# Graph neighbour aggregation followed by a top-2 routed expert feed-forward layer

A Trainium2 kernel in raw Bass, and a series of changes to it. Each change is traced through the code, then its result is given.

The first phase goes through 32 tiles of 128 tokens: Pool loads adjacency, DVE transposes it into `at`, PE multiplies it with the projected features held as fp16 high and low parts, and DVE and ACT apply the residual, normalisation and top-2 routing. Pool then scatters each token's row, once per chosen expert, into the DRAM tensor `rows`, where expert `e` owns `ROOM` rows from `e * ROOM`; the pad rows come from `first_pads`, `spare_pads` and `write_pads`. DVE turns the expert counts into a table `tab` of blocks, and the second phase streams blocks of 128 rows through `load_block`, two expert matmuls with Gelu between them, and an accumulating store. The first eight blocks are fixed as the first block of experts 0 to 7, and the later ones come from `tab`. Every engine runs its own instruction stream, and named semaphores with counted waits order the streams and the DMAs.

## The inputs

The reference program's inputs, by name, type and shape:

~~~text
x: float32 [4096, 256]
adj: float32 [4096, 4096]
L0_gnn_W: float32 [256, 256]
L0_gnn_b: float32 [256]
L0_ffn_Wr: float32 [256, 16]
L0_ffn_br: float32 [16]
L0_ffn_W1: float32 [16, 256, 512]
L0_ffn_b1: float32 [16, 512]
L0_ffn_W2: float32 [16, 512, 256]
L0_ffn_b2: float32 [16, 256]
~~~

## The kernel

This version passes the check below. Parts that the changes do not touch are left out, as marked.

~~~python
from contextlib import ExitStack
import numpy as np
import concourse.bass as bass
from concourse import mybir
ALU = mybir.AluOpType
ACT = mybir.ActivationFunctionType
AX_X = mybir.AxisListType.X
F32 = mybir.dt.float32
F16 = mybir.dt.float16
I32 = mybir.dt.int32
U32 = mybir.dt.uint32
P = 128
N = 4096
D = 256
E = 16
H = 512
TOPK = 2
T = N // P
DC = D // P
HC = H // P
CH = 4
CW = N // CH
JC = CW // P
AB = 4
DEPTH = 2
LAG = 6
XR = 4
SG = 2.0 ** 8
QUEUE = ((0, 1), (2, 3))
PADS = ((0, 2), (2, 4), (4, 6), (6, 8), (8, 16))
TURN = 2
Q = 4
PQ = P // Q
RUN = 4
WE = 2 * (DC * H + HC * D)
EARLY = E // 2
G = 2 * CH
GRAPH = 4
XC = CH
XT = T // XC
HW = D + 2
EPS = 1e-5
CAP = N
BLOCKS = N * TOPK // P + E - 1
U = 8
ROUNDS = (BLOCKS + U - 1) // U
LATE = 4
ROOM = CAP + P
PLACES = E * ROOM + P
RW = 272
SX = 2.0 ** 11
SY = 2.0 ** 9
SW = 2.0 ** 8
SH = 2.0 ** 6
def build(nc, x, adj, gnn_W, gnn_b, Wr, br, W1, b1, W2, b2, out):
    ctx = ExitStack()
    def sb(name, shape, dt):
        return ctx.enter_context(nc.sbuf_tensor(name, shape, dt))
    def sem(name):
        return ctx.enter_context(nc.semaphore(name))
    rows = nc.dram_tensor("rows", (PLACES, RW), F32, kind="Internal").ap()
# ... lines 62 to 66 left out
    yh, yl = yparts[:, :, 0:HW], yparts[:, :, HW:HW + D]
    def w_at(e, which, part):
        return e * WE + (2 * which + part) * DC * H
    abuf = sb("abuf", [P, AB * Q * CW], F16)
# ... lines 71 to 114 left out
    dif8 = sb("dif8", [P, XT], F32)
    minus = sb("minus", [P, T], F32)
    shift0 = sb("shift0", [P, T], F32)
    pooled = sb("pooled", [P, D], F32)
    x1 = orows[:, 0, :]
    xfT = orows[:, 1, :]
    parts = [feat[:, k, :, 0:D].bitcast(F16).rearrange("p k (v d) -> p v k d", v=2) for k in range(2)]
    rowinfo = feat[:, :, :, D:D + 2]
    pad_at = sb("pad_at", [1, E], I32)
    pad_least = sb("pad_least", [1, E], F32)
    warm = sb("warm", [P, 1], F32)
    base = [orows[:, 7 - k, :] for k in range(2)]
    deg = sb("deg", [P, 2], F32)
    bst = sb("bst", [P, 6], F32)
    mv = sb("mv", [P, 2], F32)
    vr = sb("vr", [P, 2], F32)
    bs = sb("bs", [P, 2], F32)
    lg = sb("lg", [P, E], F32)
    ex2 = sb("ex2", [P, 1], F32)
# ... lines 134 to 154 left out
    banks = [ctx.enter_context(nc.psum_tensor(f"bank{i}", [P, 512], F32)) for i in range(8)]
# ... lines 156 to 165 left out
    S = {}
    def ev(name):
        if name not in S:
            S[name] = sem(name)
        return S[name]
    def after(eng, name, t):
        eng.wait_ge(ev(name), t + 1)
    def passed(eng):
        eng.sem_inc(ev("passed"), 1)
    CONSTANTS = 16
    base_out = [sem(f"base_out{k}") for k in range(2)]
    x_in = [sem(f"x_in{c}") for c in range(XC)]
    a_in = [sem(f"a_in{k}") for k in range(AB)]
    w_in = [sem(f"w_in{k}") for k in range(2)]
    w_late = [sem(f"w_late{k}") for k in range(2)]
    listed = [sem(f"listed{c}") for c in range(2)]
    padded = [sem(f"padded{k}") for k in range(len(PADS))]
    xg_in = [sem(f"xg_in{c}") for c in range(U)]
    added = [sem(f"added{k}") for k in range(2)]
    def after_added(eng, q, r):
        n = q * (U // 2) + r // 2
        eng.wait_ge(added[r % 2], (n + 1) * 16)
    def landed(eng, sems, q, r):
        eng.wait_ge(sems[r], (q + 1) * 16)
# ... lines 190 to 192 left out
    def load_adj(eng, i, k, b):
        eng.dma_start(arrived[b * PQ:(b + 1) * PQ, k % AB, :, :],
                      adj_v[bass.ds(pair(i, k), 1), k % 2, b, :, :, :].rearrange("n i a c -> i (n a) c"))\
           .then_inc(a_in[k % AB], 16)
    def load_x(eng, c, b):
        eng.dma_start(xin[b * PQ:(b + 1) * PQ, c * XT:(c + 1) * XT, :].rearrange("p (n h) d -> p n (h d)", h=2),
                      x_v[b][:, c * XT // 2:(c + 1) * XT // 2, :]).then_inc(x_in[c], 16)
# ... lines 200 to 203 left out
    def tile(i, k):
        return i * RUN + k
    def pair(i, k):
        return i * (RUN // 2) + k // 2
    def chunk(k, c, ahead):
        return k + (c + ahead) // CH, (c + ahead) % CH
    def over_tiles(eng, step):
        for k in range(RUN):
            step(0, k)
        with eng.Fori(1, T // RUN - 1) as i:
            for k in range(RUN):
                step(i, k)
        for k in range(RUN + DEPTH):
            step(T // RUN - 1, k)
    def is_(t, cond):
        return cond(t) if isinstance(t, int) else True
    def over_blocks(eng, step):
        for q in range(LATE):
            for r in range(U):
                step(q, r)
        with eng.Fori(LATE, ROUNDS - 1) as q:
            for r in range(U):
                step(q, r)
        for r in range(BLOCKS + 2 - U * (ROUNDS - 1)):
            step(ROUNDS - 1, r)
    def late(q, r):
        return (U * q + r) // 2 if isinstance(q, int) and r % 2 and U * q + r < 4 * (E - EARLY) else None
    def w_dram(e, which):
        return (W1, W2)[which][bass.ds(e, 1), :, :].rearrange("a (c p) n -> p (a c) n", p=P)
    def staged(slot, which):
        return wst[:, slot, :].rearrange("p (c n) -> p c n", c=(DC, HC)[which])
    def shift(q, r, k):
        return q + (r + k) // U, (r + k) % U
    def exists(q, r):
        return not isinstance(q, int) or 0 <= U * q + r < BLOCKS
    def blk(q, r):
        return q * U + r
    def fixed(q):
        return isinstance(q, int) and q == 0
    def is_block(at, q, r):
        return isinstance(at[0], int) and at == (q, r)
    def in_table(q, r):
        return blk(q, r) - U
    def write_pads(eng, which):
        eng.wait_ge(ev("counted_out"), 1)
        for e in range(*PADS[which]):
            at_place = eng.value_load(pad_at[0:1, e:e + 1], min_val=e * ROOM, max_val=e * ROOM + CAP)
            eng.dma_start(rows[bass.ds(at_place, P), :], pad[:, :]).then_inc(padded[which], 16)
    def after_pads(eng, which):
        first, end = PADS[which]
        eng.wait_ge(padded[which], 16 * (end - first))
    block = ctx.enter_context(nc.Block())
    @block.sync
    def _(sp):
        for b in QUEUE[0]:
            load_x(sp, 0, b)
        sp.dma_start(wg_arrival, gnn_W.rearrange("(c p) n -> p c n", p=P)).then_inc(ev("w_gnn_in"), 16)
        for b in QUEUE[0]:
            load_x(sp, 1, b)
        for dst, src in consts:
            sp.dma_start(dst, src).then_inc(ev("consts_in"), 16)
        for c in (2, 3):
            for b in QUEUE[0] + QUEUE[1]:
                load_x(sp, c, b)
        def store_base(i, k):
            after(sp, "base_made", tile(i, k))
            sp.dma_start(out_v[bass.ds(pair(i, k), 1), k % 2, :, :, :].rearrange("n a i d -> (n a) i d"), base[k % 2])\
              .then_inc(base_out[k % 2], 16)
        b1_v = b1.rearrange("(c e) h -> c (e h)", c=CH).unsqueeze(1)
        def load_b1(c):
            sp.wait_ge(ev("at_made"), (T - AB + c + 1) * CH)
            n = E * H // CH
            sp.dma_start(b1all[:, c * n:(c + 1) * n], b1_v[c].broadcast_to([P, n])).then_inc(ev("b1_in"), 16)
        def step(i, k):
            t = tile(i, k)
            if is_(t, lambda t: 2 <= t < T + 2):
                store_base(i, k - 2)
            if isinstance(t, int) and T - 2 <= t < T + 2:
                load_b1(t - T + 2)
            if isinstance(t, int) and t == 0:
                sp.wait_ge(ev("b2_cut"), 1)
                after(sp, "b2_zeros", 0)
                sp.dma_start(b2hl[E:2 * E, :], b2l).then_inc(ev("b2_in"), 16)
                after(sp, "pad_made", 0)
                sp.dma_start(rows[0:U * ROOM, :].rearrange("(e r) w -> r e w", r=ROOM)[0:P, :, :],
                             pad[:, :].unsqueeze(1).broadcast_to([P, U, RW])).then_inc(ev("first_pads"), 16)
            if k % 2 == 0 and is_(t, lambda t: t < T):
                which = k // 2
                if is_(i, lambda i: i >= 1):
                    sp.wait_ge(ev("w_cut"), i * 2 + which - 1)
                sp.dma_start(staged(which, which), w_dram(i, which)).then_inc(w_in[which], 16)
        over_tiles(sp, step)
        def load_block(q, r):
            if not isinstance(q, int) or q > 0:
                after_added(sp, q - 1, r)
            if fixed(q):
                row = r * ROOM
            else:
                passed(sp)
                row = sp.value_load(tab[0:1, bass.ds(in_table(q, r), 1)], min_val=0, max_val=PLACES - P)
            sp.dma_start(xg[r], rows[bass.ds(row, P), :]).then_inc(xg_in[r], 16)
        def load_late(j):
            sp.wait_ge(ev("w_cut"), 2 * EARLY + (j - 1 if j >= 2 else 0))
            sp.dma_start(staged(j % 2, j % 2), w_dram(EARLY + j // 2, j % 2)).then_inc(w_late[j % 2], 16)
        AHEAD = 4
        def bstep(q, r):
            if late(q, r) is not None and late(q, r) + 2 < 2 * (E - EARLY):
                load_late(late(q, r) + 2)
            nxt = shift(q, r, AHEAD)
            if fixed(q) and r < len(PADS) - 1:
                write_pads(sp, r)
            if is_block(nxt, 1, 0):
                after(sp, "table_made", 0)
                sp.wait_ge(ev("spare_pads"), 16)
                for which in range(len(PADS)):
                    after_pads(sp, which)
            if exists(*nxt):
                load_block(*nxt)
        load_late(0)
        load_late(1)
        for odd in (0, 1):
            sp.wait_ge(listed[odd], 16 * TOPK * T // 2)
        sp.wait_ge(ev("multiplied"), T * CH)
        for r in range(AHEAD):
            load_block(0, r)
        over_blocks(sp, bstep)
        for b in (BLOCKS - 2, BLOCKS - 1):
            after_added(sp, *divmod(b, U))
    @block.tensor
    def _(pe):
        def own_product(t):
            if is_(t, lambda t: t >= 1):
                after(pe, "own_copied", t - 1)
            pe.matmul(ps_Z[:, 0:D], gb_ones[:, :], gbm[:, :], start=True, stop=False)
            high, low = own_parts(t)
            pe.matmul(ps_Z[:, 0:D], id16[:, :], high, start=False, stop=False)
            pe.matmul(ps_Z[:, 0:D], id16[:, :], low, start=False, stop=True).then_inc(ev("own_made"), 1)
        def xf_T(s, odd):
            after(pe, "xf_made", s)
# ... lines 343 to 354 left out
        def rank(v, odd):
            after(pe, "mask_made", v)
            pe.matmul(ps_P[:, 0:E], before[:, :], msk[:, odd, :], start=False, stop=True, skip_group_check=True)\
              .then_inc(ev("ranked"), 1)
        def count(v, odd):
            after(pe, "place_read", v)
            pe.matmul(ps_P[:, 0:E], rest[:, :], msk[:, odd, :], start=False, stop=True, skip_group_check=True)\
              .then_inc(ev("counted"), 1)
        def own_parts(t):
            return [part.rearrange("p n d -> p (n d)")
                    for part in (yh[:, bass.ds(t, 1), 0:D], yl[:, bass.ds(t, 1), :])]
        def own_rows(t, odd):
            for part in own_parts(t):
                pe.matmul(ps_acc[odd][:, 0:D], id16[:, :], part, start=False, stop=False)
# ... lines 369 to 395 left out
        def first_tile():
            for n in range(T + LAG):
# ... lines 398 to 402 left out
                if j >= 0:
                    if j % JC == 0:
                        pe.wait_ge(ev("at_made"), j // JC + 1)
                    after(pe, "y_low", j)
                    neighbours(0, j)
# ... lines 408 to 412 left out
        def step(i, k):
            t, odd = tile(i, k), k % 2
            s, r = t - 1, t - 2
            has_t = is_(t, lambda t: 1 <= t < T)
            has_s = is_(s, lambda s: 0 <= s < T)
            has_r = is_(r, lambda r: 0 <= r < T)
            for g in range(G):
                c, half = divmod(g, 2)
                if has_t and not half:
                    pe.wait_ge(ev("at_made"), t * CH + c + 1)
                    if c == 0 and is_(t, lambda t: t >= 2):
                        after(pe, "pooled", t - 2)
                if has_t:
                    for j in range(g * JC // 2, (g + 1) * JC // 2):
                        neighbours(odd, j)
                if g == 0 and has_t:
                    own_rows(t, odd)
                    own_product(t)
                if g == 4 and has_r:
                    rank(r, odd)
                if g == 5 and has_s:
                    xf_T(s, 1 - odd)
                if g == 6 and has_r:
                    count(r, odd)
                if g == 7 and has_s:
                    logits(s)
        pe.wait_ge(ev("constants"), CONSTANTS)
        pe.wait_ge(ev("w_gnn_in"), 16)
        pe.matmul(ps_P[:, 0:E], ones16[:, :], firsts[:, :], start=True, stop=True)
        first_tile()
        over_tiles(pe, step)
        def tokens_T(q, r):
            landed(pe, xg_in, q, r)
            for c in range(2 * DC):
                mm = pe.transpose(q_x[r % 2][:, c * P:(c + 1) * P], xg16[r][:, c * P:(c + 1) * P], id16[:, :])
            mm.then_inc(ev("tokens_T"), 1)
        expert = {}
        def expert_of(q, r):
            if fixed(q):
                return r
            return pe.value_load(tab[0:1, bass.ds(in_table(q, r) + P, 1)], min_val=0, max_val=E - 1)
# ... lines 454 to 465 left out
                    n += 1
            mm.then_inc(ev("hidden"), 1)
        def hidden_T(q, r):
            after(pe, "gelued", blk(q, r))
            for c in range(HC):
                mm = pe.transpose(q_g[r % 2][:, c * P:(c + 1) * P], hg[r % 2][:, c * P:(c + 1) * P], id32[:, :])
            mm.then_inc(ev("hidden_T"), 1)
        def expert_out(q, r):
            e = expert[r] if r < U - 2 else expert_of(q, r)
            if is_block((q, r), 0, 0):
                after(pe, "table_made", 0)
                after(pe, "earlier_made", 0)
            after(pe, "low_cut", blk(q, r))
            if not isinstance(q, int) or blk(q, r) >= 2:
                after(pe, "weighted", blk(q, r) - 2)
            n = 0
            pe.matmul(q_o[r % 2][:, 0:D], sel[:, bass.ds(e, 1)].broadcast_to([P, P]), b2hl[:, :], start=True, stop=False)
            for c in range(HC):
                high, low = hh[:, r % 2, c * P:(c + 1) * P], hl[:, r % 2, c * P:(c + 1) * P]
                wh = wall[:, bass.ds(w_at(e, 1, 0) + c * D, D)]
                wl = wall[:, bass.ds(w_at(e, 1, 1) + c * D, D)]
                for a, w in ((high, wh), (high, wl), (low, wh)):
                    mm = pe.matmul(q_o[r % 2][:, 0:D], a, w, start=False, stop=n == 3 * HC - 1)
                    n += 1
            mm.then_inc(ev("expert_out"), 1)
        pe.wait_ge(ev("table_step"), 14)
        for k, c in enumerate((3, 4)):
            mm = pe.matmul(ps_R[0:1, k * P:(k + 1) * P], tbl[:, c:c + 1], id32[:, :], start=True, stop=True)
        mm.then_inc(ev("table_T"), 1)
        after(pe, "earlier_ready", 0)
        pe.matmul(ps_S[0:1, 0:P], tbl[:, 5:6], id32[:, :], start=True, stop=True).then_inc(ev("earlier_T"), 1)
        pe.wait_ge(ev("b2_in"), 16)
        pe.wait_ge(ev("sel_made"), 3)
        tokens_T(0, 0)
        def bstep(q, r):
            prev, prev2, nxt = shift(q, r, -1), shift(q, r, -2), shift(q, r, 1)
            if exists(q, r):
                hidden(q, r)
            if exists(*nxt):
                tokens_T(*nxt)
            if exists(*prev):
# ... lines 507 to 511 left out
    def _(act):
        def cut_high_weights(i, which):
            act.wait_ge(w_in[which], i * 16 + 16)
            n = DC * H
            act.activation(wall[:, bass.ds(w_at(i, which, 0), n)], wst[:, which, :], ACT.Copy, scale=SW)\
               .then_inc(ev("w_high"), 1)
        def copy_xf_T(r):
            after(act, "xf_T", r)
            if is_(r, lambda r: r >= 1):
                after(act, "logits", r - 1)
            act.activation(xfT, ps_X[:, 0:D], ACT.Copy).then_inc(ev("xf_T_copied"), 1)
        def copy_own(t):
            after(act, "own_made", t)
            if is_(t, lambda t: t >= 1):
                after(act, "pooled", t - 1)
            act.activation(qs, ps_Z[:, 0:D], ACT.Copy, scale=1.0 / SY).then_inc(ev("own_copied"), 1)
        def high_part(i, k):
# ... lines 529 to 532 left out
            act.activation(parts[k % 2][:, 0, :, :], xf_twice[k % 2], ACT.Copy)\
               .then_inc(ev("high_made"), 1)
        def place_numbers(i, k):
            r = tile(i, k)
            after(act, "place_sum", r)
            if is_(r, lambda r: r >= 2):
                act.wait_ge(listed[k % 2], pair(i, k) * 16 * TOPK)
            act.activation(posi[:, k % 2, :], posf[:, :], ACT.Copy).then_inc(ev("placed"), 1)
        def make_base(i, k):
# ... lines 542 to 547 left out
            after(act, "base_shift", r)
            act.activation(base[k % 2], x1, ACT.Identity, scale=bs[:, 0:1], bias=bs[:, 1:2]).then_inc(ev("base_made"), 1)
        def exps(v):
            after(act, "top_l", v)
            if is_(v, lambda v: v >= 1):
                after(act, "weight_put", v - 1)
            act.activation(ex2[:, :], p8[:, 0:1], ACT.Exp, scale=-1.0, bias=p8[:, 1:2]).then_inc(ev("exps_made"), 1)
# ... lines 555 to 561 left out
        def copy_x_T(n):
            after(act, "x_T", n)
            if n >= 2:
                after(act, "y_made", n - 2)
            act.activation(xnT[:, n % 2, :], ps_xT[n % 2][:, 0:D], ACT.Copy).then_inc(ev("x_T_copied"), 1)
        def high_y(n):
            after(act, "y_made", n)
            act.activation(yh[:, n, 0:D], ps_Y[n % 2][:, 0:D], ACT.Copy, scale=SY).then_inc(ev("y_high"), 1)
# ... lines 570 to 572 left out
        for n in range(T + 2):
# ... lines 574 to 579 left out
            if n == 2:
                act.wait_ge(ev("consts_in"), 16 * len(consts))
                act.activation(gbm[:, :], gb, ACT.Copy, scale=SG).then_inc(ev("gb_high"), 1)
        after(act, "b2_zeros", 0)
        act.activation(b2hl[0:E, :], b2s, ACT.Copy, scale=SW).then_inc(ev("b2_high"), 1)
        def step(i, k):
            t = tile(i, k)
            s, r = t - 1, t - 2
            has_s = is_(s, lambda s: 0 <= s < T)
            has_r = is_(r, lambda r: 0 <= r < T)
            if has_r:
                high_part(i, k - 2)
                exps(r)
            if is_(t, lambda t: t < T):
                copy_own(t)
            if has_s:
                make_base(i, k - 1)
            if has_r:
                place_numbers(i, k - 2)
            if has_s:
                copy_xf_T(s)
            if k % 2 == 1 and is_(t, lambda t: t < T):
                cut_high_weights(i, k // 2)
        over_tiles(act, step)
        act.activation(warm[:, :], mhalf[:, 0:1], ACT.Gelu).then_inc(ev("gelu_warm"), 1)
        write_pads(act, len(PADS) - 1)
        after(act, "x1_made", T - 1)
        act.wait_ge(ev("multiplied"), T * CH)
        def cut_high_late(j):
            act.wait_ge(w_late[j % 2], j // 2 * 16 + 16)
            n = DC * H
            a = w_at(EARLY + j // 2, j % 2, 0)
            act.activation(wall[:, a:a + n], wst[:, j % 2, :], ACT.Copy, scale=SW).then_inc(ev("w_high"), 1)
        def gelu(q, r):
            after(act, "biased", blk(q, r))
            act.activation(hg[r % 2], hg[r % 2], ACT.Gelu).then_inc(ev("gelued"), 1)
        def cut_high(q, r):
            after(act, "hidden_T", blk(q, r))
            if not isinstance(q, int) or blk(q, r) >= 2:
                after(act, "expert_out", blk(q, r) - 2)
            act.activation(hh[:, r % 2, :], q_g[r % 2][:, :], ACT.Copy, scale=SH).then_inc(ev("high_cut"), 1)
# ... lines 621 to 630 left out
    def _(dve):
        V = dve
        def stats_of(c, k):
            if k == 0:
                V.wait_ge(x_in[c], 16 * Q)
            V.bn_stats(st6[:, c, k, :], xin[:, c * XT + k, :]).then_inc(ev("bn"), 1)
        def stats(c):
# ... lines 638 to 640 left out
            V.tensor_tensor(mean[:, c * XT:(c + 1) * XT], m_e, m_o, ALU.add).then_inc(ev("mean_sum"), 1)
            V.tensor_tensor(dif8[:, :], m_e, m_o, ALU.subtract).then_inc(ev("dif"), 1)
            V.tensor_tensor(var8[:, c, :], v_e, v_o, ALU.add).then_inc(ev("var_sum"), 1)
            after(V, "mean_sum", c)
# ... lines 645 to 659 left out
        def transpose_chunk(i, k, c):
            n = tile(i, k) * CH + c
            V.wait_ge(a_in[k % AB], (tile(i, k) - k % AB) * (16 * Q // AB) + 16 * Q)
            if is_(n, lambda n: n >= CH):
                V.wait_ge(ev("multiplied"), n - CH + 1)
            V.transpose(at[:, c, :].bitcast(I32).rearrange("p (n a i) -> p a n i", a=Q, i=PQ),
                        arrived[:, k % AB, :, c * CW // CH:(c + 1) * CW // CH].bitcast(I32)
                        .rearrange("p a (n q) -> p a n q", q=PQ))\
             .then_inc(ev("at_made"), 1)
        def low_y(n):
            after(V, "y_high", n)
            V.scalar_tensor_tensor(out=yl[:, n, :], in0=ps_Y[n % 2][:, 0:D], scalar=SY, in1=yh[:, n, 0:D],
                                   op0=ALU.mult, op1=ALU.subtract).then_inc(ev("y_low"), 1)
        for k in range(XT):
            stats_of(0, k)
        stats(0)
        for c in range(XC):
# ... lines 677 to 687 left out
            if c == 0:
                after(V, "gb_high", 0)
                V.scalar_tensor_tensor(out=gbm[P // 2:P, :], in0=gb[P // 2:P, :], scalar=SG, in1=gbm[P // 2:P, :],
                                       op0=ALU.mult, op1=ALU.subtract).then_inc(ev("gb_cut"), 1)
        after(V, "b2_high", 0)
        V.scalar_tensor_tensor(out=b2l, in0=b2s, scalar=SW, in1=b2hl[0:E, :],
                               op0=ALU.mult, op1=ALU.subtract).then_inc(ev("b2_cut"), 1)
        def degree(s, odd):
            V.wait_ge(ev("multiplied"), s * CH + CH)
            V.tensor_scalar(deg[:, 0:1], ps_acc[odd][:, D:D + 1], 1.0, SY, ALU.max, ALU.mult).then_inc(ev("degree"), 1)
        def one_over_degree(s):
            after(V, "degree", s)
            V.reciprocal(deg[:, 1:2], deg[:, 0:1]).then_inc(ev("dinv"), 1)
        def pool_y(s, odd):
            after(V, "own_copied", s)
            after(V, "dinv", s)
            V.scalar_tensor_tensor(out=pooled[:, :], in0=ps_acc[odd][:, 0:D], scalar=deg[:, 1:2], in1=qs,
                                   op0=ALU.mult, op1=ALU.add).then_inc(ev("pooled"), 1)
        def residual(s):
# ... lines 707 to 709 left out
            V.scalar_tensor_tensor(out=x1, in0=pooled[:, :], scalar=0.0,
                                   in1=xin[:, bass.ds(s, 1), :].rearrange("p n d -> p (n d)"),
                                   op0=ALU.max, op1=ALU.add).then_inc(ev("x1_made"), 1)
        def x1_stats(s):
            after(V, "x1_made", s)
            V.bn_stats(bst[:, :], x1).then_inc(ev("x1_stats"), 1)
        def x1_aggr(s):
            after(V, "x1_stats", s)
            passed(V)
            V.bn_aggr(mv[:, :], bst[:, :]).then_inc(ev("x1_aggr"), 1)
        def x1_var(s):
            after(V, "x1_aggr", s)
            V.tensor_scalar(vr[:, 0:1], mv[:, 1:2], EPS, SX ** -2, ALU.add, ALU.mult).then_inc(ev("x1_var"), 1)
        def cut_low_weights(i, which):
            after(V, "w_high", i * 2 + which)
            n = DC * H
            V.scalar_tensor_tensor(out=wall[:, bass.ds(w_at(i, which, 1), n)], in0=wst[:, which, :], scalar=SW,
                                   in1=wall[:, bass.ds(w_at(i, which, 0), n)],
                                   op0=ALU.mult, op1=ALU.subtract).then_inc(ev("w_cut"), 1)
        def norm_x1(s, odd):
            after(V, "x1_rstd", s)
# ... lines 731 to 739 left out
        def add_router_bias(r):
            after(V, "logits", r)
            V.scalar_tensor_tensor(out=lg[:, :], in0=ps_S[:, 0:E], scalar=1.0 / SX, in1=brb[:, :],
                                   op0=ALU.mult, op1=ALU.add).then_inc(ev("lg_made"), 1)
        def top_values(r):
            after(V, "lg_made", r)
            if is_(r, lambda r: r >= 1):
                after(V, "exps_made", r - 1)
            passed(V)
            V.max(p8[:, :], lg[:, :]).then_inc(ev("top_l"), 1)
        def top_indices(r):
            after(V, "top_l", r)
            passed(V)
            V.max_index(i8[:, :], p8[:, :], lg[:, :]).then_inc(ev("top_i"), 1)
        def index_numbers(r):
            after(V, "top_i", r)
            V.tensor_copy(i2[:, :], i8[:, 0:2]).then_inc(ev("top_if"), 1)
        def one_hots(r, odd):
            after(V, "top_if", r)
            V.tensor_tensor(oh[:, odd, :, :], iota_e[:, :].unsqueeze(1).broadcast_to([P, 2, E]),
                            i2[:, :].unsqueeze(2).broadcast_to([P, 2, E]), ALU.is_equal).then_inc(ev("hot"), 1)
        def mask(r, odd):
            after(V, "hot", r)
            if is_(r, lambda r: r >= 2):
                after(V, "counted", r - 2)
            V.tensor_tensor(msk[:, odd, :], oh[:, odd, 0, :], oh[:, odd, 1, :], ALU.add).then_inc(ev("mask_made"), 1)
        def put_places(i, j):
            v, odd = tile(i, j), j % 2
            after(V, "ranked", v)
            V.tensor_tensor(junk[:, :, :], oh[:, odd, :, :], ps_P[:, 0:E].unsqueeze(1).broadcast_to([P, 2, E]), ALU.mult)\
             .then_inc(ev("place_read"), 1)
            after(V, "exps_made", v)
            V.tensor_scalar(sc[:, 0:1], ex2[:, :], 1.0, 1e-9, ALU.add, ALU.max).then_inc(ev("top_sum"), 1)
            after(V, "place_read", v)
            if is_(v, lambda v: v >= 2):
                V.wait_ge(listed[odd], pair(i, j) * 16 * TOPK)
            if is_(v, lambda v: v >= 1):
                after(V, "placed", v - 1)
            V.tensor_reduce(posf[:, :], junk[:, :, :], AX_X, ALU.add).then_inc(ev("place_sum"), 1)
            after(V, "top_sum", v)
            V.reciprocal(sc[:, 1:2], sc[:, 0:1]).then_inc(ev("top_inv"), 1)
            V.tensor_copy(rowinfo[:, odd, :, 0].bitcast(I32), ids[:, bass.ds(v, 1)].broadcast_to([P, TOPK]))\
             .then_inc(ev("rows_put"), 1)
            after(V, "top_inv", v)
            V.tensor_scalar(rowinfo[:, odd, 0, 1:2], sc[:, 1:2], 1.0 / (SH * SW), None, ALU.mult)\
             .then_inc(ev("weight0_put"), 1)
            V.tensor_scalar(rowinfo[:, odd, 1, 1:2], ex2[:, :], sc[:, 1:2], 1.0 / (SH * SW), ALU.mult, ALU.mult)\
             .then_inc(ev("weight_put"), 1)
        def low_part(r, odd):
            after(V, "high_made", r)
            V.tensor_tensor(parts[odd][:, 1, :, :], xf_twice[odd], parts[odd][:, 0, :, :], ALU.subtract)\
             .then_inc(ev("low_made"), 1)
        V.wait_ge(ev("constants"), CONSTANTS)
        V.wait_ge(ev("consts_in"), 16 * len(consts))
        V.tensor_scalar(odd_p[:, :], iota_p[:, :], 0.5, -0.25, ALU.mult, ALU.add).then_inc(ev("odd_step"), 1)
        after(V, "odd_step", 0)
        V.tensor_scalar(odd_p[:, :], odd_p[:, :], 2.0 ** 23, None, ALU.add).then_inc(ev("odd_step"), 1)
        after(V, "odd_step", 1)
        V.tensor_scalar(odd_p[:, :], odd_p[:, :], 2.0 ** 23, -2.0, ALU.subtract, ALU.mult).then_inc(ev("odd_step"), 1)
        after(V, "odd_step", 2)
        V.tensor_scalar(odd_p[:, :], odd_p[:, :], iota_p[:, 0:1], None, ALU.add).then_inc(ev("odd_step"), 1)
        def step(i, k):
            t, odd = tile(i, k), k % 2
            s, r = t - 1, t - 2
            has_s = is_(s, lambda s: 0 <= s < T)
            has_r = is_(r, lambda r: 0 <= r < T)
            def turn(j):
                k2, c2 = chunk(k, j, TURN)
                if is_(tile(i, k2), lambda t2: 1 <= t2 < T):
                    transpose_chunk(i, k2, c2)
            if has_s:
                degree(s, 1 - odd)
            if isinstance(r, int) and r == T - 1:
                low_part(r, odd)
            if has_r:
                add_router_bias(r)
            if has_s:
                one_over_degree(s)
            if has_r:
                top_values(r)
            if has_s:
                pool_y(s, 1 - odd)
            if has_r:
                top_indices(r)
            if has_s:
                residual(s)
            if has_r:
                index_numbers(r)
            if has_s:
                x1_stats(s)
            if has_r:
                one_hots(r, odd)
            if has_s:
                x1_aggr(s)
            if has_r:
                mask(r, odd)
            if has_s:
                x1_var(s)
            turn(0)
            if has_s:
                norm_x1(s, 1 - odd)
            turn(1)
            if has_r:
                put_places(i, k - 2)
            if isinstance(r, int) and r == T - 2:
                low_part(r, odd)
            turn(2)
            turn(3)
            if k % 2 == 1 and is_(t, lambda t: t < T):
                cut_low_weights(i, k // 2)
        over_tiles(V, step)
        after(V, "counted", T - 1)
        V.tensor_tensor(pad_at[:, :], ps_P[0:1, 0:E], pad_least[:, :], ALU.max).then_inc(ev("counted_out"), 1)
        V.tensor_copy(run[:, :], ps_P[:, 0:E]).then_inc(ev("run_copied"), 1)
        after(V, "run_copied", 0)
        V.tensor_scalar(cnt[:, :], run[:, :], P / 2 - 0.5, 1.0 / P, ALU.add, ALU.mult).then_inc(ev("table_step"), 1)
        V.wait_ge(ev("table_step"), 1)
        V.tensor_scalar(cnt[:, :], cnt[:, :], 2.0 ** 23, None, ALU.add).then_inc(ev("table_step"), 1)
        V.wait_ge(ev("table_step"), 2)
        V.scalar_tensor_tensor(out=nblk[:, :], in0=cnt[:, :], scalar=2.0 ** 23, in1=first_block[:, :],
                               op0=ALU.subtract, op1=ALU.subtract).then_inc(ev("table_step"), 1)
        V.wait_ge(ev("table_step"), 3)
        V.tensor_scalar(nblk[:, :], nblk[:, :], 0.0, None, ALU.max).then_inc(ev("table_step"), 1)
        V.wait_ge(ev("table_step"), 4)
        V.wait_ge(ev("w_cut"), 2 * EARLY)
# ... lines 865 to 888 left out
        after(V, "table_T", 0)
        V.tensor_copy(tab[:, :], ps_R[0:1, 0:2 * P]).then_inc(ev("table_made"), 1)
        V.tensor_scalar(tbl[:, 5:6], tbl[:, 1:2], odd_p[:, 0:1], 0.5, ALU.add, ALU.mult)\
         .then_inc(ev("earlier_step"), 1)
# ... lines 893 to 902 left out
        after(V, "low_made", T - 1)
        V.tensor_copy(earlier[:, :], ps_S[0:1, 0:P]).then_inc(ev("earlier_made"), 1)
        after(V, "table_made", 0)
        V.wait_ge(ev("b1_in"), 16 * CH)
        for k in range(2):
            V.wait_ge(base_out[k], 16 * T // 2)
        def copy_tokens_T(q, r):
            after(V, "tokens_T", blk(q, r))
            if not isinstance(q, int) or blk(q, r) >= 2:
                after(V, "hidden", blk(q, r) - 2)
            V.tensor_copy(xgT[:, r % 2, :], q_x[r % 2][:, 0:2 * D]).then_inc(ev("tokens_T_copied"), 1)
        def expert_of(q, r):
            if fixed(q):
                return r
            return V.value_load(tab[0:1, bass.ds(in_table(q, r) + P, 1)], min_val=0, max_val=E - 1)
# ... lines 918 to 924 left out
        def cut_low(q, r):
            after(V, "high_cut", blk(q, r))
            V.scalar_tensor_tensor(out=hl[:, r % 2, :], in0=q_g[r % 2][:, :], scalar=SH, in1=hh[:, r % 2, :],
                                   op0=ALU.mult, op1=ALU.subtract).then_inc(ev("low_cut"), 1)
        def weigh(q, r):
            after(V, "expert_out", blk(q, r))
# ... lines 931 to 934 left out
        def cut_low_late(j):
            after(V, "w_high", 2 * EARLY + j)
            n = DC * H
            a, b = w_at(EARLY + j // 2, j % 2, 0), w_at(EARLY + j // 2, j % 2, 1)
            V.scalar_tensor_tensor(out=wall[:, b:b + n], in0=wst[:, j % 2, :], scalar=SW, in1=wall[:, a:a + n],
                                   op0=ALU.mult, op1=ALU.subtract).then_inc(ev("w_cut"), 1)
        copy_tokens_T(0, 0)
        def bstep(q, r):
# ... lines 943 to 957 left out
    def _(pool):
        L = pool
# ... lines 960 to 964 left out
        L.affine_select(out=id32[:, :], in_=id32[:, :], compare_op=ALU.not_equal, fill=1.0, base=0,
                        pattern=[[-1, P]], channel_multiplier=1).then_inc(ev("p_id32"), 1)
        L.wait_ge(ev("p_id32"), 2)
        L.tensor_copy(id16[:, :], id32[:, :]).then_inc(ev("constants"), 1)
        L.wait_ge(ev("p_ones16"), 1)
        L.affine_select(out=before[:, :], in_=ones16[:, :], compare_op=ALU.is_gt, fill=0.0, base=0,
                        pattern=[[1, P]], channel_multiplier=-1).then_inc(ev("constants"), 1)
        L.iota(iota_e[:, :], [[1, E]], base=0, channel_multiplier=0, allow_small_or_imprecise_dtypes=True)\
         .then_inc(ev("constants"), 1)
        L.iota(iota_p[:, :], [[0, 1]], base=0, channel_multiplier=1, allow_small_or_imprecise_dtypes=True)\
         .then_inc(ev("constants"), 1)
        for a in range(Q):
            L.wait_ge(ev("constants"), 4 + a)
            L.iota(ids[a * PQ:(a + 1) * PQ, :], [[2 * PQ, T // 2], [1, 2]], base=a * CW, channel_multiplier=2)\
             .then_inc(ev("constants"), 1)
        L.wait_ge(ev("constants"), 4 + Q)
        L.affine_select(out=rest[:, :], in_=ones16[:, :], compare_op=ALU.is_ge, fill=0.0, base=0,
                        pattern=[[-1, P]], channel_multiplier=1).then_inc(ev("constants"), 1)
        L.iota(run[:, :], [[ROOM, E]], base=0, channel_multiplier=0, allow_small_or_imprecise_dtypes=True)\
         .then_inc(ev("p_run"), 1)
        after(L, "p_run", 0)
        L.affine_select(out=run[:, :], in_=run[:, :], compare_op=ALU.is_ge, fill=0.0, base=0,
                        pattern=[[0, E]], channel_multiplier=-1).then_inc(ev("p_run"), 1)
        after(L, "p_run", 1)
        L.tensor_copy(firsts[:, :], run[:, :]).then_inc(ev("constants"), 1)
        for half in (0, 1):
            L.iota(first_block[:, half * EARLY:E - EARLY + half * EARLY], [[ROOM // P, EARLY]],
                   base=half * EARLY * ROOM // P + 1 - half, channel_multiplier=0,
                   allow_small_or_imprecise_dtypes=True).then_inc(ev("constants"), 1)
        L.memset(mhalf[:, :], -0.5).then_inc(ev("constants"), 1)
        for first, end in ((0, U), (U, E)):
            L.iota(pad_least[:, first:end], [[ROOM, end - first]], base=first * ROOM + (P if first == 0 else 0),
                   channel_multiplier=0, allow_small_or_imprecise_dtypes=True).then_inc(ev("constants"), 1)
        L.memset(pad[:, :], 0.0).then_inc(ev("pad_zero"), 1)
        L.memset(feat[:, :, :, D:RW], 0.0).then_inc(ev("constants"), 1)
        after(L, "pad_zero", 0)
        L.iota(pad[:, D:D + 1].bitcast(I32), [[0, 1]], base=N, channel_multiplier=1).then_inc(ev("pad_made"), 1)
        L.memset(sel[:, :], 0.0).then_inc(ev("sel_made"), 1)
        for k in range(2):
            L.wait_ge(ev("sel_made"), 1 + k)
            L.affine_select(out=sel[:, :], in_=sel[:, :], compare_op=ALU.not_equal, fill=SH, base=-E * k,
                            pattern=[[-1, E]], channel_multiplier=1).then_inc(ev("sel_made"), 1)
        def rstd0(c):
            after(L, "var_ready", c)
# ... lines 1009 to 1021 left out
        after(L, "pad_made", 0)
        L.dma_start(rows[E * ROOM:PLACES, :], pad[:, :]).then_inc(ev("spare_pads"), 16)
        L.wait_ge(ev("constants"), CONSTANTS)
        L.memset(tri, 1.0).then_inc(ev("tri_ones"), 1)
        after(L, "tri_ones", 0)
        L.affine_select(out=tri, in_=tri, compare_op=ALU.is_ge, fill=0.0, base=0,
                        pattern=[[1, E], [-1, E]], channel_multiplier=0).then_inc(ev("tri_made"), 1)
        def more_adj(i, k):
            t = tile(i, k)
            if is_(t, lambda t: t >= AB):
                L.wait_ge(ev("at_made"), t * CH - (AB - 1) * CH)
            for b in range(Q):
                load_adj(L, i, k, b)
        def rstd1(s):
            after(L, "x1_var", s)
            L.tensor_tensor(vr[:, 1:2], vr[:, 0:1], mhalf[:, 0:1], ALU.pow).then_inc(ev("x1_rstd"), 1)
        def low_part(s, odd):
            after(L, "high_made", s)
            L.tensor_tensor(parts[odd][:, 1, :, :], xf_twice[odd], parts[odd][:, 0, :, :], ALU.subtract)\
             .then_inc(ev("low_made"), 1)
        def list_tokens(s, odd):
            after(L, "placed", s)
            after(L, "rows_put", s)
            after(L, "weight0_put", s)
            after(L, "weight_put", s)
            after(L, "high_made", s)
            after(L, "low_made", s)
            if isinstance(s, int) and s == 0:
                L.wait_ge(ev("first_pads"), 16)
            passed(L)
            for k in range(TOPK):
                at_place = bass.IndirectOffsetOnAxis(ap=posi[:, odd, k:k + 1].bitcast(U32), axis=0)
                L.indirect_dma_start(rows, at_place, feat[:, odd, k, :], None).then_inc(listed[odd], 16)
        def step(i, k):
            t, odd = tile(i, k), k % 2
            s, r = t - 1, t - 2
            if is_(t, lambda t: t + AB - 1 < T):
                more_adj(i, k + AB - 1)
            if is_(s, lambda s: 0 <= s < T):
                rstd1(s)
            if is_(r, lambda r: 0 <= r < T - 2):
                low_part(r, odd)
            if is_(r, lambda r: 0 <= r < T):
                list_tokens(r, odd)
        over_tiles(L, step)
        for k in range(2):
            L.wait_ge(base_out[k], 16 * T // 2)
        def add_results(q, r):
            after(L, "weighted", blk(q, r))
            if not isinstance(q, int) or blk(q, r) >= 2:
                after_added(L, *shift(q, r, -2))
            if fixed(q):
# ... lines 1074 to 1090 left out
_INS = ['x', 'adj', 'L0_gnn_W', 'L0_gnn_b', 'L0_ffn_Wr', 'L0_ffn_br', 'L0_ffn_W1', 'L0_ffn_b1', 'L0_ffn_W2', 'L0_ffn_b2']
_OUTS = [((N, D), 'float32')]
def kernel(**inputs):
# ... lines 1094 to 1099 left out
    for name in _INS:
        a = _np.ascontiguousarray(inputs[name])
        arrays[f"in_{name}_dram"] = a
        args.append(nc.dram_tensor(f"in_{name}_dram", a.shape, _mybir.dt.from_np(a.dtype), kind="ExternalInput").ap())
    for i, (shape, dtype) in enumerate(_OUTS):
        dt = _mybir.dt.from_np(_np.dtype(dtype))
        args.append(nc.dram_tensor(f"out_{i}_dram", shape, dt, kind="ExternalOutput").ap())
# ... lines 1107 to 1111 left out
~~~

## The check

Each version is built for the chip and then run in the instruction-level simulator with its race detector on. The run must end, and the outputs must be finite and agree with the reference within bounds. A version can fail by a data race (a PSUM bank conflict among them), a semaphore race, a deadlock, NaN or inf, wrong values, a read of memory that it has not written, or a refusal by the build. The simulator fills memory that was never written with NaN and refuses most reads of bytes that still belong to an earlier tile.

## Change 1, to the kernel above

~~~diff
--- before.py
+++ after.py
@@ -265,6 +265,9 @@
         for c in (2, 3):
             for b in QUEUE[0] + QUEUE[1]:
                 load_x(sp, c, b)
+        after(sp, "pad_made", 0)
+        sp.dma_start(rows[0:U * ROOM, :].rearrange("(e r) w -> r e w", r=ROOM)[0:P, :, :],
+                     pad[:, :].unsqueeze(1).broadcast_to([P, U, RW])).then_inc(ev("first_pads"), 16)
         def store_base(i, k):
             after(sp, "base_made", tile(i, k))
             sp.dma_start(out_v[bass.ds(pair(i, k), 1), k % 2, :, :, :].rearrange("n a i d -> (n a) i d"), base[k % 2])\
@@ -284,9 +287,6 @@
                 sp.wait_ge(ev("b2_cut"), 1)
                 after(sp, "b2_zeros", 0)
                 sp.dma_start(b2hl[E:2 * E, :], b2l).then_inc(ev("b2_in"), 16)
-                after(sp, "pad_made", 0)
-                sp.dma_start(rows[0:U * ROOM, :].rearrange("(e r) w -> r e w", r=ROOM)[0:P, :, :],
-                             pad[:, :].unsqueeze(1).broadcast_to([P, U, RW])).then_inc(ev("first_pads"), 16)
             if k % 2 == 0 and is_(t, lambda t: t < T):
                 which = k // 2
                 if is_(i, lambda i: i >= 1):
@@ -321,9 +321,11 @@
                 load_block(*nxt)
         load_late(0)
         load_late(1)
+        write_pads(sp, 0)
         for odd in (0, 1):
             sp.wait_ge(listed[odd], 16 * TOPK * T // 2)
         sp.wait_ge(ev("multiplied"), T * CH)
+        after_pads(sp, 0)
         for r in range(AHEAD):
             load_block(0, r)
         over_blocks(sp, bstep)
@@ -472,9 +474,6 @@
             mm.then_inc(ev("hidden_T"), 1)
         def expert_out(q, r):
             e = expert[r] if r < U - 2 else expert_of(q, r)
-            if is_block((q, r), 0, 0):
-                after(pe, "table_made", 0)
-                after(pe, "earlier_made", 0)
             after(pe, "low_cut", blk(q, r))
             if not isinstance(q, int) or blk(q, r) >= 2:
                 after(pe, "weighted", blk(q, r) - 2)
~~~

The change issues the `first_pads` DMA earlier on the SP queue, adds `write_pads(sp, 0)` and `after_pads(sp, 0)` ahead of the first `load_block`, and drops two waits from `expert_out`. Two things are to be checked: whether PE's writes of `q_o` and reads of `tab` stay ordered after the copies behind `table_made` and `earlier_made`, and whether both `write_pads(sp, 0)` writes are ordered against every `load_block` reading those rows.

PE enters `expert_out(0, 0)` through `after(pe, "low_cut", blk(q, r))`. DVE raises `low_cut` in `cut_low`, queued behind both copies, out of `ps_R` into `tab` and out of `ps_S` into `earlier`. VectorE's queue is strict FIFO (the Trainium skill, "PSUM — Partial Sum Buffer"), so `q_o` is written after both reads. PE reads `tab` only for `q >= 1`. Ahead of that, `tokens_T(1, 0)` waits for `load_block(1, 0)`, which SP issues after `after(sp, "table_made", 0)`.

For experts 0 and 1 `pad_at` is at least `e * ROOM + P`, so the fixed loads of rows `r * ROOM` to `r * ROOM + 127` never touch those pads. The first writes bring `padded[0]` to 32, which `after_pads(sp, 0)` awaits. `bstep(0, 0)` writes the same rows again. Before the first table load SP also waits for 32 on `padded[1]`, raised by later SP DMAs. All span 16 engines, and an engine's increment lands after all its earlier writes (the Trainium skill, "DMA: Bandwidth & Descriptors"). Both writes precede every table load.

Verdict: it passes the check.

Result: the version passed the check.

## Change 2, on top of change 1

~~~diff
--- before.py
+++ after.py
@@ -172,7 +172,7 @@
         eng.wait_ge(ev(name), t + 1)
     def passed(eng):
         eng.sem_inc(ev("passed"), 1)
-    CONSTANTS = 16
+    CONSTANTS = 15
     base_out = [sem(f"base_out{k}") for k in range(2)]
     x_in = [sem(f"x_in{c}") for c in range(XC)]
     a_in = [sem(f"a_in{k}") for k in range(AB)]
@@ -321,11 +321,9 @@
                 load_block(*nxt)
         load_late(0)
         load_late(1)
-        write_pads(sp, 0)
         for odd in (0, 1):
             sp.wait_ge(listed[odd], 16 * TOPK * T // 2)
         sp.wait_ge(ev("multiplied"), T * CH)
-        after_pads(sp, 0)
         for r in range(AHEAD):
             load_block(0, r)
         over_blocks(sp, bstep)
@@ -474,6 +472,9 @@
             mm.then_inc(ev("hidden_T"), 1)
         def expert_out(q, r):
             e = expert[r] if r < U - 2 else expert_of(q, r)
+            if is_block((q, r), 0, 0):
+                after(pe, "table_made", 0)
+                after(pe, "earlier_made", 0)
             after(pe, "low_cut", blk(q, r))
             if not isinstance(q, int) or blk(q, r) >= 2:
                 after(pe, "weighted", blk(q, r) - 2)
@@ -991,9 +992,8 @@
                    base=half * EARLY * ROOM // P + 1 - half, channel_multiplier=0,
                    allow_small_or_imprecise_dtypes=True).then_inc(ev("constants"), 1)
         L.memset(mhalf[:, :], -0.5).then_inc(ev("constants"), 1)
-        for first, end in ((0, U), (U, E)):
-            L.iota(pad_least[:, first:end], [[ROOM, end - first]], base=first * ROOM + (P if first == 0 else 0),
-                   channel_multiplier=0, allow_small_or_imprecise_dtypes=True).then_inc(ev("constants"), 1)
+        L.iota(pad_least[:, :], [[ROOM, E]], base=P, channel_multiplier=0, allow_small_or_imprecise_dtypes=True)\
+         .then_inc(ev("constants"), 1)
         L.memset(pad[:, :], 0.0).then_inc(ev("pad_zero"), 1)
         L.memset(feat[:, :, :, D:RW], 0.0).then_inc(ev("constants"), 1)
         after(L, "pad_zero", 0)
~~~

The change fills `pad_least` with one iota based at `P`, sets `CONSTANTS` to 15, removes the early `write_pads(sp, 0)` and its wait, and restores two waits in `expert_out`. Two things are to be checked: whether every row that `load_block` reads for experts `U` to `E - 1` is written under the new floor, and whether `constants` receives exactly the increments its waiters count.

For experts 8 to 15 `first_pads` writes nothing, since it covers `rows[0:U * ROOM, :]`. Their rows come from the scatters, at `e * ROOM` to `e * ROOM + c - 1` for `c` tokens, and from `write_pads(act, len(PADS) - 1)`, which writes 128 rows from `pad_at`. That place is the maximum of `e * ROOM + c` and `pad_least`. The single iota has `base=P`, so the floor is now `e * ROOM + 128` for these experts as well, where the version it starts from had `e * ROOM`.

Take `c` = 100. Rows 0 to 99 of the expert are scattered and the pad fills rows 128 to 255. Rows 100 to 127 have no writer. `cnt` rounds to `33 * e + 1` and `first_block` is `33 * e`, so `nblk` is 1 and a 128-row block is loaded there. Routing sets `c`, and no line keeps it at 128 or above.

`constants` holds: one iota replaces two, leaving 15 increments against `CONSTANTS = 15`. For any of experts 8 to 15 with 1 to 127 tokens, the load brings never-written NaN out of `rows`.

Verdict: it produces NaN or inf.

Result: the version produced NaN or inf.

~~~text
NonfiniteError: rows has 29104 nan elements, 83.59375%
~~~

## Change 3, on top of change 1

~~~diff
--- before.py
+++ after.py
@@ -27,7 +27,7 @@
 XR = 4
 SG = 2.0 ** 8
 QUEUE = ((0, 1), (2, 3))
-PADS = ((0, 2), (2, 4), (4, 6), (6, 8), (8, 16))
+PADS = ((0, 4), (4, 8), (8, 16))
 TURN = 2
 Q = 4
 PQ = P // Q
@@ -121,7 +121,6 @@
     parts = [feat[:, k, :, 0:D].bitcast(F16).rearrange("p k (v d) -> p v k d", v=2) for k in range(2)]
     rowinfo = feat[:, :, :, D:D + 2]
     pad_at = sb("pad_at", [1, E], I32)
-    pad_least = sb("pad_least", [1, E], F32)
     warm = sb("warm", [P, 1], F32)
     base = [orows[:, 7 - k, :] for k in range(2)]
     deg = sb("deg", [P, 2], F32)
@@ -272,17 +271,18 @@
             after(sp, "base_made", tile(i, k))
             sp.dma_start(out_v[bass.ds(pair(i, k), 1), k % 2, :, :, :].rearrange("n a i d -> (n a) i d"), base[k % 2])\
               .then_inc(base_out[k % 2], 16)
-        b1_v = b1.rearrange("(c e) h -> c (e h)", c=CH).unsqueeze(1)
-        def load_b1(c):
-            sp.wait_ge(ev("at_made"), (T - AB + c + 1) * CH)
+        def load_b1():
+            sp.wait_ge(ev("at_made"), T * CH)
+            b1_v = b1.rearrange("(c e) h -> c (e h)", c=CH).unsqueeze(1)
             n = E * H // CH
-            sp.dma_start(b1all[:, c * n:(c + 1) * n], b1_v[c].broadcast_to([P, n])).then_inc(ev("b1_in"), 16)
+            for c in range(CH):
+                sp.dma_start(b1all[:, c * n:(c + 1) * n], b1_v[c].broadcast_to([P, n])).then_inc(ev("b1_in"), 16)
         def step(i, k):
             t = tile(i, k)
             if is_(t, lambda t: 2 <= t < T + 2):
                 store_base(i, k - 2)
-            if isinstance(t, int) and T - 2 <= t < T + 2:
-                load_b1(t - T + 2)
+            if isinstance(t, int) and t == T:
+                load_b1()
             if isinstance(t, int) and t == 0:
                 sp.wait_ge(ev("b2_cut"), 1)
                 after(sp, "b2_zeros", 0)
@@ -310,13 +310,12 @@
             if late(q, r) is not None and late(q, r) + 2 < 2 * (E - EARLY):
                 load_late(late(q, r) + 2)
             nxt = shift(q, r, AHEAD)
-            if fixed(q) and r < len(PADS) - 1:
-                write_pads(sp, r)
+            if is_block(nxt, 0, PADS[1][0]):
+                after_pads(sp, 1)
             if is_block(nxt, 1, 0):
                 after(sp, "table_made", 0)
                 sp.wait_ge(ev("spare_pads"), 16)
-                for which in range(len(PADS)):
-                    after_pads(sp, which)
+                after_pads(sp, 2)
             if exists(*nxt):
                 load_block(*nxt)
         load_late(0)
@@ -493,6 +492,8 @@
         mm.then_inc(ev("table_T"), 1)
         after(pe, "earlier_ready", 0)
         pe.matmul(ps_S[0:1, 0:P], tbl[:, 5:6], id32[:, :], start=True, stop=True).then_inc(ev("earlier_T"), 1)
+        after(pe, "table_made", 0)
+        after(pe, "earlier_made", 0)
         pe.wait_ge(ev("b2_in"), 16)
         pe.wait_ge(ev("sel_made"), 3)
         tokens_T(0, 0)
@@ -601,7 +602,8 @@
                 cut_high_weights(i, k // 2)
         over_tiles(act, step)
         act.activation(warm[:, :], mhalf[:, 0:1], ACT.Gelu).then_inc(ev("gelu_warm"), 1)
-        write_pads(act, len(PADS) - 1)
+        write_pads(act, 1)
+        write_pads(act, 2)
         after(act, "x1_made", T - 1)
         act.wait_ge(ev("multiplied"), T * CH)
         def cut_high_late(j):
@@ -784,10 +786,6 @@
              .then_inc(ev("weight0_put"), 1)
             V.tensor_scalar(rowinfo[:, odd, 1, 1:2], ex2[:, :], sc[:, 1:2], 1.0 / (SH * SW), ALU.mult, ALU.mult)\
              .then_inc(ev("weight_put"), 1)
-        def low_part(r, odd):
-            after(V, "high_made", r)
-            V.tensor_tensor(parts[odd][:, 1, :, :], xf_twice[odd], parts[odd][:, 0, :, :], ALU.subtract)\
-             .then_inc(ev("low_made"), 1)
         V.wait_ge(ev("constants"), CONSTANTS)
         V.wait_ge(ev("consts_in"), 16 * len(consts))
         V.tensor_scalar(odd_p[:, :], iota_p[:, :], 0.5, -0.25, ALU.mult, ALU.add).then_inc(ev("odd_step"), 1)
@@ -808,8 +806,6 @@
                     transpose_chunk(i, k2, c2)
             if has_s:
                 degree(s, 1 - odd)
-            if isinstance(r, int) and r == T - 1:
-                low_part(r, odd)
             if has_r:
                 add_router_bias(r)
             if has_s:
@@ -840,15 +836,13 @@
             turn(1)
             if has_r:
                 put_places(i, k - 2)
-            if isinstance(r, int) and r == T - 2:
-                low_part(r, odd)
             turn(2)
             turn(3)
             if k % 2 == 1 and is_(t, lambda t: t < T):
                 cut_low_weights(i, k // 2)
         over_tiles(V, step)
         after(V, "counted", T - 1)
-        V.tensor_tensor(pad_at[:, :], ps_P[0:1, 0:E], pad_least[:, :], ALU.max).then_inc(ev("counted_out"), 1)
+        V.tensor_copy(pad_at[:, :], ps_P[0:1, 0:E]).then_inc(ev("counted_out"), 1)
         V.tensor_copy(run[:, :], ps_P[:, 0:E]).then_inc(ev("run_copied"), 1)
         after(V, "run_copied", 0)
         V.tensor_scalar(cnt[:, :], run[:, :], P / 2 - 0.5, 1.0 / P, ALU.add, ALU.mult).then_inc(ev("table_step"), 1)
@@ -991,9 +985,6 @@
                    base=half * EARLY * ROOM // P + 1 - half, channel_multiplier=0,
                    allow_small_or_imprecise_dtypes=True).then_inc(ev("constants"), 1)
         L.memset(mhalf[:, :], -0.5).then_inc(ev("constants"), 1)
-        for first, end in ((0, U), (U, E)):
-            L.iota(pad_least[:, first:end], [[ROOM, end - first]], base=first * ROOM + (P if first == 0 else 0),
-                   channel_multiplier=0, allow_small_or_imprecise_dtypes=True).then_inc(ev("constants"), 1)
         L.memset(pad[:, :], 0.0).then_inc(ev("pad_zero"), 1)
         L.memset(feat[:, :, :, D:RW], 0.0).then_inc(ev("constants"), 1)
         after(L, "pad_zero", 0)
@@ -1045,8 +1036,6 @@
             after(L, "weight_put", s)
             after(L, "high_made", s)
             after(L, "low_made", s)
-            if isinstance(s, int) and s == 0:
-                L.wait_ge(ev("first_pads"), 16)
             passed(L)
             for k in range(TOPK):
                 at_place = bass.IndirectOffsetOnAxis(ap=posi[:, odd, k:k + 1].bitcast(U32), axis=0)
@@ -1058,9 +1047,8 @@
                 more_adj(i, k + AB - 1)
             if is_(s, lambda s: 0 <= s < T):
                 rstd1(s)
-            if is_(r, lambda r: 0 <= r < T - 2):
+            if is_(r, lambda r: 0 <= r < T):
                 low_part(r, odd)
-            if is_(r, lambda r: 0 <= r < T):
                 list_tokens(r, odd)
         over_tiles(L, step)
         for k in range(2):
~~~

The change regroups `PADS` into three, drops `pad_least`, the `first_pads` wait and DVE's `low_part`, gathers the `b1` loads, moves pad writes and adds two PE waits. Two things are to be checked: whether the `first_pads` DMA into `rows` is ordered against the scatters of `list_tokens`, and whether each `load_block` follows the pad writes of the rows it reads.

SP still issues the `first_pads` DMA, and Pool's wait for it is deleted. `list_tokens(0)` first waits for `placed`, which belongs to step 2 of the tile loop.

The pads add up: group 0 gives 4 × 16 = 64 before the first load, group 1 gives 64 awaited at block (0, 4), and group 2 gives 128 awaited at (1, 0). What decides lies ahead of both places.

`constants` had sixteen increments: `id16`, `before`, `iota_e`, `iota_p`, four for `ids`, `rest`, `firsts`, two for `first_block`, `mhalf`, two for `pad_least`, and `feat`. The `pad_least` pair is removed, leaving 14, while `CONSTANTS` stays 16. PE stops at `pe.wait_ge(ev("constants"), CONSTANTS)` before `first_tile()`. ACT's `copy_x_T(0)` then never sees `x_T`, and `high_y(0)` never sees `y_made`. DVE's `low_y(0)` waits for `y_high`. `b2_high` comes after ACT's loop, so `b2_cut` is never raised and SP stops at its step 0. Pool's fourteen increments are already spent, and its own wait for 16 stands ahead of its tile loop. No engine can move.

Verdict: it deadlocks.

Result: the version deadlocked.

~~~text
DeadlockException: Deadlock detected!
simulate(): machine quiescent with 24 timeline(s) still parked — deadlock:
  core 0 I-11037: parked on SemWait { wait: SyncWait { sync_type: semaphore, id: 204, ant_name: Some("var_ready"), wait_mode: sem_ge_imm, wait_value: Some(2), wait_reg: None }, receive_overhead_ns: 35 }
  core 0 I-11039: parked on DeviceAcquire { device: Engine { engine: Pool, component: WAIT_STAGE }, role: OTHER, parts: DeviceParts { mask: 65535, mode: 0 } }
  core 0 I-72: parked on SemWait { wait: SyncWait { sync_type: semaphore, id: 133, ant_name: Some("b2_cut"), wait_mode: sem_ge_imm, wait_value: Some(1), wait_reg: None }, receive_overhead_ns: 0 }
[cut]
~~~

## Change 4, on top of change 1

~~~diff
--- before.py
+++ after.py
@@ -321,11 +321,9 @@
                 load_block(*nxt)
         load_late(0)
         load_late(1)
-        write_pads(sp, 0)
         for odd in (0, 1):
             sp.wait_ge(listed[odd], 16 * TOPK * T // 2)
         sp.wait_ge(ev("multiplied"), T * CH)
-        after_pads(sp, 0)
         for r in range(AHEAD):
             load_block(0, r)
         over_blocks(sp, bstep)
@@ -474,6 +472,9 @@
             mm.then_inc(ev("hidden_T"), 1)
         def expert_out(q, r):
             e = expert[r] if r < U - 2 else expert_of(q, r)
+            if is_block((q, r), 0, 0):
+                after(pe, "table_made", 0)
+                after(pe, "earlier_made", 0)
             after(pe, "low_cut", blk(q, r))
             if not isinstance(q, int) or blk(q, r) >= 2:
                 after(pe, "weighted", blk(q, r) - 2)
~~~

The change removes `write_pads(sp, 0)` and `after_pads(sp, 0)` ahead of the first `load_block` and puts the `table_made` and `earlier_made` waits back into `expert_out`. Two things are to be checked: whether `first_pads` and `listed` alone leave every row read by `load_block(0, r)` written and ordered, and whether `table_made` and `earlier_made` are reached without needing PE's first `expert_out`.

`load_block(0, r)` uses `row = r * ROOM` and reads 128 rows, for `r` from 0 to 7. The `first_pads` DMA writes exactly rows 0 to 127 of those eight experts, after `pad_made`. Pool's `list_tokens(0)` waits for `first_pads` at 16 before the first scatter. Each tile adds 2 × 16 to `listed[odd]`, and 16 tiles per parity give 512, the value of `16 * TOPK * T // 2`, which SP awaits on both semaphores before the first load. The order is pad, scatter, read. The pads that `bstep` writes for these experts start at `e * ROOM + P` or later, outside the fixed blocks.

`table_made` comes from DVE's copy out of `ps_R`, behind `table_T`. PE raises `table_T` and `earlier_T` before `tokens_T(0, 0)`, so ahead of any `expert_out`. `earlier_made` follows `after(V, "low_made", T - 1)`, which Pool's 30 `low_part` calls and DVE's own two satisfy in the tile loops. The wait for `w_cut` at `2 * EARLY` is also met there. Neither semaphore takes anything from `expert_out(0, 0)`, so its two waits are satisfied.

Verdict: it passes the check.

Result: the version passed the check.

## Change 5, on top of change 4

~~~diff
--- before.py
+++ after.py
@@ -272,17 +272,18 @@
             after(sp, "base_made", tile(i, k))
             sp.dma_start(out_v[bass.ds(pair(i, k), 1), k % 2, :, :, :].rearrange("n a i d -> (n a) i d"), base[k % 2])\
               .then_inc(base_out[k % 2], 16)
-        b1_v = b1.rearrange("(c e) h -> c (e h)", c=CH).unsqueeze(1)
-        def load_b1(c):
-            sp.wait_ge(ev("at_made"), (T - AB + c + 1) * CH)
+        def load_b1():
+            sp.wait_ge(ev("at_made"), T * CH)
+            b1_v = b1.rearrange("(c e) h -> c (e h)", c=CH).unsqueeze(1)
             n = E * H // CH
-            sp.dma_start(b1all[:, c * n:(c + 1) * n], b1_v[c].broadcast_to([P, n])).then_inc(ev("b1_in"), 16)
+            for c in range(CH):
+                sp.dma_start(b1all[:, c * n:(c + 1) * n], b1_v[c].broadcast_to([P, n])).then_inc(ev("b1_in"), 16)
         def step(i, k):
             t = tile(i, k)
             if is_(t, lambda t: 2 <= t < T + 2):
                 store_base(i, k - 2)
-            if isinstance(t, int) and T - 2 <= t < T + 2:
-                load_b1(t - T + 2)
+            if isinstance(t, int) and t == T:
+                load_b1()
             if isinstance(t, int) and t == 0:
                 sp.wait_ge(ev("b2_cut"), 1)
                 after(sp, "b2_zeros", 0)
~~~

The change replaces four `load_b1` calls, spread over SP's last steps, with one call at step `T` that waits for `at_made` at `T * CH` and issues all four DMAs. Two things are to be checked: whether `at_made` reaches `T * CH` without needing anything SP issues after that wait, and whether memory under `b1all` has no other pending access once that count is reached.

`at_made` gets one increment per `transpose_chunk`. At step `k` the turns take chunks 2 and 3 of that tile and chunks 0 and 1 of the next, so the 128th comes at DVE's step 31, in `turn(1)`. It needs `multiplied` at 127 - 4 + 1 = 124, from PE's tile 30, and `a_in[3]` at 28 × 16 + 64 = 512, from Pool's loads. SP waits in its step 32. Its last weight load was issued at step 30, and the store of tile 30 stands ahead of the wait. After the wait SP still has the store of tile 31, whose `base_out` count is awaited after the tile loops of Pool and DVE. No circle forms.

In the version it starts from, quarter `c` of `b1all` waited for `(T - AB + c + 1) * CH`: 116, 120, 124 and 128. Now each quarter waits for 128. The count only rises, so every transpose behind the old values is complete; at 128 all reads of `arrived` are done, and `a_in` shows that the loads feeding them landed. Four DMAs still give `b1_in` the 64 that DVE awaits.

Verdict: it passes the check.

Result: the version passed the check.
